# A change to a kernel

A Trainium2 kernel in raw Bass. Each change is traced through the code before it is run; then its result is given, and at the end why.

## The inputs

The reference program's inputs, by name, type and shape:

~~~text
L0_attn_x: float32 [2, 1024, 128]
L0_attn_Wq: float32 [128, 128]
L0_attn_bq: float32 [128]
L0_attn_Wk: float32 [128, 1024]
L0_attn_bk: float32 [1024]
L0_attn_Wv: float32 [128, 1024]
L0_attn_bv: float32 [1024]
L0_attn_Wo: float32 [1024, 128]
L0_attn_bo: float32 [128]
L0_attn_Wc: float32 [8, 64]
L0_ffn_group_centroids: float32 [8, 128]
L0_ffn_expert_centroids: float32 [32, 128]
L0_ffn_bias: float32 [32]
L0_ffn_wg: float32 [32, 128, 256]
L0_ffn_wu: float32 [32, 128, 256]
L0_ffn_wd: float32 [32, 256, 128]
L0_ffn_sg: float32 [128, 256]
L0_ffn_su: float32 [128, 256]
L0_ffn_sd: float32 [256, 128]
~~~

## The kernel

This version passes the check below. Parts that the changes do not touch are left out, as marked.

~~~python
from contextlib import ExitStack
import concourse.bass as bass
from concourse import mybir
F32 = mybir.dt.float32
F32R = mybir.dt.float32r
BF16 = mybir.dt.bfloat16
U32 = mybir.dt.uint32
I32 = mybir.dt.int32
ALU = mybir.AluOpType
ACT = mybir.ActivationFunctionType
AX = mybir.AxisListType
P = 128
B, T, D = 2, 1024, 128
NT = B * T // P
HT = T // P
E, G, K = 32, 8, 4
EG = E // G
KG = G // 2
HID = 256
HC = HID // P
CAP = int(B * T / E * K * 1.25)
PAIR = 2 * CAP
PT = PAIR // P
NPAIR = E // 2
SLOTS = E * CAP
SKIP = 2 * SLOTS
NH, LAT, HD = 16, 64, 8
HG = 4
NG = NH // HG
RW = 32
R0 = 2
VW = LAT + 1
SCALE = 1.0 / 8.0
NEG = -1.0e30
C_ID, C_TRI, C_CS, C_CT, C_I8, C_I32 = 0, 128, 256, 384, 512, 520
C_SQ, C_LQ, C_SK, C_LK, C_S2, C_L2, C_EPS, C_ONE, C_N = 552, 553, 554, 555, 556, 557, 558, 560, 688
ROWS = [(i, c, min(512, (i + 1) * P) if c == 0 else (i - 3) * P) for i in range(HT) for c in range(1 + i // 4)]
NS = 2 * len(ROWS)
CHUNKS = [(j, j * P, 512 - j * P, 0) for j in range(4)] + \
         [(j, max(512, j * P), 1024 - max(512, j * P), 1) for j in range(8)]
NC = len(CHUNKS)
SLOT = HG * NC
def s_steps_at(n):
    return range(3 * (n - 4) // 4, 3 * (n - 3) // 4) if 4 <= n < 36 else range(0)
def program(nc, x, Wq, bq, WkT, bk, Wv, bv, Wo, bo, WcT, gcen, ecen, ebias, wg, wu, wd, sg, su, sd, consts, out):
    xbuf = nc.dram_tensor("xbuf", [SLOTS, D], F32).ap()
    ybuf = nc.dram_tensor("ybuf", [SLOTS, D], F32).ap()
    x_t = x.rearrange("b (n p) d -> p (b n) d", p=P)
    out_t = out.rearrange("b (n p) d -> p (b n) d", p=P)
    with ExitStack() as ctx:
        def sb(name, shape, dt=F32):
            return ctx.enter_context(nc.sbuf_tensor(name, shape, dt))
        def sem(name):
            return ctx.enter_context(nc.semaphore(name))
        PS = ctx.enter_context(nc.psum_tensor("PS", [P, 8, 512], F32))
        def flat(b0, n):
            return PS[:, b0:b0 + n, :].rearrange("p b n -> p (b n)")
# ... lines 58 to 65 left out
        xnT = sb("xnT", [P, NT * P])
        cen = sb("cen", [G + E, D])
        cenn = sb("cenn", [G + E, D])
        cenT = sb("cenT", [P, G + E])
# ... lines 70 to 78 left out
        rn = sb("rn", [P, HT])
        gs = sb("gs", [P, HT, G])
        es = sb("es", [P, HT, E])
# ... lines 82 to 102 left out
        yg = sb("yg", [P, HT, K, D])
# ... lines 104 to 126 left out
        M = sb("M", [P, HT, HG, RW])
        pT = sb("pT", [P, 4, 512])
        rec = sb("rec", [P, 2, 4, 1])
        area_o = sb("area_o", [P, HT * NH * LAT])
        area_v = sb("area_v", [P, HT * NH * VW + P - VW])
        def parts(area, first, *shapes):
            views, at = [], first
            for shape, pattern, sizes in shapes:
                v = area[:, at:at + shape]
                views.append(v.rearrange(pattern, **sizes) if pattern else v)
                at += shape
            assert at <= area.shape[1]
            return views
# ... lines 140 to 144 left out
        xeT0, xeT1 = parts(area_o, 4 * HC * 512, *[(PAIR, None, None)] * 2)
        xeT = [xeT0, xeT1]
        rows = (PAIR, "p (t d) -> p t d", dict(d=D))
        yo0, yo1, oh = parts(area_o, 4 * HC * 512 + 2 * PAIR, rows, rows, (HT * K * E, "p (n e) -> p n e", dict(e=E)))
        yo = [yo0, yo1]
        wkT, = parts(area_o, 0, (NH * LAT, None, None))
        wide = (2 * HID, "p (a n) -> p a n", dict(a=2))
        deep = (2 * HC * D, "p (a c n) -> p a c n", dict(a=2, c=HC))
        wgt0, wgt1, wut0, wut1, wdt0, wdt1, xe0, xe1, pc, geq = parts(
            area_v, 0, wide, wide, wide, wide, deep, deep, rows, rows,
            (HT * K * E, "p (n e) -> p n e", dict(e=E)), (HT * K * G, "p (n e) -> p n e", dict(e=G)))
        wgt, wut, wdt, xe = [wgt0, wgt1], [wut0, wut1], [wdt0, wdt1], [xe0, xe1]
        yT = parts(area_v, 0, (T, None, None), (T, None, None))
        s_const = sem("s_const")
        s_x = sem("s_x")
        s_cen = sem("s_cen")
# ... lines 161 to 164 left out
        s_dve = sem("s_dve")
# ... lines 166 to 176 left out
        xnT_ready = sem("xnT_ready")
        nrm_ready = sem("nrm_ready")
        sc_ready = sem("sc_ready")
        sel_ready = sem("sel_ready")
        gd_ready = sem("gd_ready")
        ge_ready = sem("ge_ready")
        cum_ready = sem("cum_ready")
        slot_ready = sem("slot_ready")
        scat = sem("scat")
# ... lines 186 to 208 left out
        qk_split = sem("qk_split")
# ... lines 210 to 214 left out
        qc_ready = sem("qc_ready")
        st_ready = sem("st_ready")
        exp_done = sem("exp_done")
        pv_done = sem("pv_done")
# ... lines 219 to 222 left out
        wo_ps = sem("wo_ps")
# ... lines 224 to 227 left out
        N_W = 13 * 16
# ... lines 229 to 322 left out
        def _(act):
            act.wait_ge(s_const, 16)
            act.wait_ge(s_cen, 48)
            nc.scalar.activation(cenn[:], cen[:], ACT.Square, accum_out=csq[:, 0:1]).then_inc(s_act, 1)
            act.wait_ge(s_act, 1)
            nc.scalar.activation(csq[:, 1:2], csq[:, 0:1], ACT.Sqrt).then_inc(s_cn, 1)
            def ln(r, H, norms):
                act.wait_ge(ln_stat, r + 1)
                nc.scalar.activation(std[:], mv[:, :, 1], ACT.Sqrt, bias=cst[:, C_EPS:C_EPS + 1]).then_inc(ln_std, 1)
                for q in range(2):
                    act.wait_ge(xnT_ps, 2 * r + q + 1)
                    nc.scalar.activation(xnT[:, H * T + 512 * q:H * T + 512 * q + 512], PS[:, q, :], ACT.Copy)\
                        .then_inc(xnT_ready, 1)
                if norms:
                    for t in range(HT):
                        act.wait_ge(xn_ready, HT * r + t + 1)
                        ins = nc.scalar.activation(sqj[:], xn[:, H * HT + t, :], ACT.Square,
                                                   accum_out=ssq[:, t:t + 1])
                        ins.then_inc(s_act, 1)
                        n_act[0] += 1
                        act.wait_ge(s_act, n_act[0])
                    nc.scalar.activation(nrm[:, H, :], ssq[:], ACT.Sqrt).then_inc(nrm_ready, 1)
            n_act = [1]
            def gates(f):
                act.wait_ge(gd_ready, f + 1)
                nc.scalar.activation(ge[:, f % 2], gd[:, f % 2], ACT.Exp).then_inc(ge_ready, 1)
            def shared(L):
                for q in range(4):
                    for c in range(HC):
                        n = 8 * L + 2 * q + c
                        act.wait_ge(sh_gu, n + 1)
                        if n >= 4:
                            act.wait_ge(sh_h, n - 3)
                        nc.scalar.activation(sil[q % 2][:, c, :], PS[:, 2 + c, :], ACT.Silu).then_inc(sh_sil, 1)
            def experts(L):
                with act.Fori(0, NPAIR // 2) as it:
                    for j in range(2):
                        act.wait_ge(xeT_ps, it * 2 + (NPAIR * L + j + 1))
                        nc.scalar.activation(xeT[j][:], flat(0, 2)[:, 0:PAIR], ACT.Copy).then_inc(xeT_sb, 1)
                        for a in range(2):
                            for c in range(HC):
                                act.wait_ge(gu_ready, it * 8 + (4 * NPAIR * L + 4 * j + 2 * a + c + 1))
                                act.wait_ge(h_ready, it * 8 + (4 * NPAIR * L + 4 * j + 2 * a + c + 1))
                                nc.scalar.activation(sil[a][:, c, 0:CAP], PS[:, 2 + c, 0:CAP], ACT.Silu)\
                                    .then_inc(sil_ready, 1)
            def qk_round(Gi):
                for q, col in ((0, C_SQ), (1, C_SK)):
                    act.wait_ge(qk_ps, 2 * Gi + q + 1)
                    if Gi and q == 0:
                        act.wait_ge(qc_ready, Gi)
                    if Gi and q == 1:
                        act.wait_ge(kz_ready, 16 * HG * Gi)
                    nc.scalar.activation((Qn, Kn)[q][:], flat(2 * q, 2), ACT.Identity,
                                         scale=cst[:, col:col + 1]).then_inc(tq_ready, 1)
            def attention(b):
                for j in range(HT):
                    act.wait_ge(v_ps, HT * b + j + 1)
                    nc.scalar.activation(vs[:, j, 0:8, 0:LAT], PS[:, 2 * (j % 2), :].rearrange("p (h l) -> p h l", l=LAT),
                                         ACT.Copy).then_inc(v_a, 1)
                qk_round(NG * b)
                for g in range(NG):
                    Gi = NG * b + g
                    for n in range(SLOT):
                        N = SLOT * Gi + n
                        if n == 1 and g + 1 < NG:
                            qk_round(Gi + 1)
                        w = CHUNKS[n % NC][2]
                        act.wait_ge(st_ready, N + 1)
                        if N >= 4:
                            act.wait_ge(pv_done, N - 3)
                        nc.scalar.activation(pT[:, N % 4, 0:w], PS[:, 4 + N % 2, 0:w], ACT.Exp).then_inc(exp_done, 1)
                for i in range(HT):
                    n = HT * b + i
                    act.wait_ge(yt_ps, n + 1)
                    if n >= 2:
                        act.wait_ge(wo_ps, n - 1)
                    nc.scalar.activation(yT[i % 2][:, 0:512], PS[:, 2 * (i % 2), :], ACT.Copy).then_inc(yt_a, 1)
            ln(0, 0, True)
            ln(1, 1, True)
            gates(0)
            gates(1)
            shared(0)
            experts(0)
            ln(2, 0, False)
            attention(0)
            ln(3, 0, True)
            gates(2)
            ln(4, 1, False)
            attention(1)
            ln(5, 1, True)
            gates(3)
            shared(1)
            experts(1)
        @block.vector
        def _(dve):
            n_dve = [0]
            def link(ins):
                n_dve[0] += 1
                ins.then_inc(s_dve, 1)
                dve.wait_ge(s_dve, n_dve[0])
# ... lines 423 to 466 left out
            def ln(r, H):
                t0 = H * HT
                for t in range(HT):
                    ins = nc.vector.bn_stats(st[:, t, :], xs[:, t0 + t, :])
                link(ins)
                for t in range(HT):
                    ins = nc.vector.bn_aggr(mv[:, t, :], st[:, t, :])
                ins.then_inc(ln_stat, 1)
                dve.wait_ge(ln_std, r + 1)
                link(nc.vector.reciprocal(rstd[:], std[:]))
                if r >= 2:
                    dve.wait_ge(scat, 32 * 16 * {2: 1, 3: 1, 4: 2, 5: 2}[r])
                for t in range(HT):
                    ts(xn[:, t0 + t, :], xs[:, t0 + t, :], mv[:, t, 0:1], rstd[:, t:t + 1], ALU.subtract, ALU.mult)\
                        .then_inc(xn_ready, 1)
            def route(f, H):
                dve.wait_ge(nrm_ready, f + 1)
                link(ts(rn[:], nrm[:, H, :], 1e-12, None, ALU.max))
                link(nc.vector.reciprocal(rn[:], rn[:]))
                dve.wait_ge(sc_ready, f + 1)
                sc = PS[:, 6, 0:HT * (G + E)].rearrange("p (t n) -> p t n", n=G + E)
                tt(gs[:], sc[:, :, 0:G], rn[:].unsqueeze(2).broadcast_to([P, HT, G]), ALU.mult)
                link(tt(es[:], sc[:, :, G:G + E], rn[:].unsqueeze(2).broadcast_to([P, HT, E]), ALU.mult))
                link(tt(es[:], es[:], ebb[:].unsqueeze(1).broadcast_to([P, HT, E]), ALU.add))
                for t in range(HT):
                    ins = nc.vector.max(v8[:, t, :], gs[:, t, :])
                link(ins)
                for t in range(HT):
                    ins = nc.vector.max_index(i8[:, t, :], v8[:, t, :], gs[:, t, :])
                link(ins)
                link(nc.vector.tensor_copy(idf[:], i8[:, :, 0:KG]))
                link(tt(geq[:], cst[:, C_I8:C_I8 + G].unsqueeze(1).broadcast_to([P, HT * KG, G]),
                        idf[:].rearrange("p t k -> p (t k)").unsqueeze(2).broadcast_to([P, HT * KG, G]), ALU.is_equal))
                link(nc.vector.tensor_reduce(gm[:], geq[:].rearrange("p (t k) g -> p t g k", k=KG), AX.X, ALU.add))
                ts(pen[:], gm[:], 1.0e9, -1.0e9, ALU.mult, ALU.add)
                gmf = gm[:].rearrange("p t g -> p (t g)").unsqueeze(2).broadcast_to([P, HT * G, EG])
                pnf = pen[:].rearrange("p t g -> p (t g)").unsqueeze(2).broadcast_to([P, HT * G, EG])
                mkf = mk[:].rearrange("p t (g e) -> p (t g) e", e=EG)
                link(tt(mkf, es[:].rearrange("p t (g e) -> p (t g) e", e=EG), gmf, ALU.mult))
                link(tt(mkf, mkf, pnf, ALU.add))
                for t in range(HT):
                    ins = nc.vector.max(v8[:, t, :], mk[:, t, :])
                link(ins)
                tt(gd[:, H], v8[:, :, 0:K], v8[:, :, 0:1].broadcast_to([P, HT, K]), ALU.subtract).then_inc(gd_ready, 1)
                for t in range(HT):
                    ins = nc.vector.max_index(i8[:, t, :], v8[:, t, :], mk[:, t, :])
                link(ins)
                link(nc.vector.tensor_copy(eif[:], i8[:, :, 0:K]))
                link(tt(oh[:], cst[:, C_I32:C_I32 + E].unsqueeze(1).broadcast_to([P, HT * K, E]),
                        eif[:].rearrange("p t k -> p (t k)").unsqueeze(2).broadcast_to([P, HT * K, E]), ALU.is_equal))
                with nc.allow_low_precision("zeros and ones"):
                    nc.vector.tensor_reduce(sel[:, H * HT:H * HT + HT, :], oh[:].rearrange("p (t k) e -> p t e k", k=K),
                                            AX.X, ALU.add).then_inc(sel_ready, 1)
                dve.wait_ge(ge_ready, f + 1)
                link(nc.vector.tensor_reduce(gsum[:], ge[:, H], AX.X, ALU.add))
                link(nc.vector.reciprocal(gsum[:], gsum[:]))
                tt(ge[:, H], ge[:, H], gsum[:].unsqueeze(2).broadcast_to([P, HT, K]), ALU.mult)
                dve.wait_ge(cum_ready, f + 1)
                cnt = PS[:, 7, H * HT * E:(H + 1) * HT * E].rearrange("p (t e) -> p t e", e=E)
                link(tt(pc[:].rearrange("p (t k) e -> p t k e", k=K), oh[:].rearrange("p (t k) e -> p t k e", k=K),
                        cnt.unsqueeze(2).broadcast_to([P, HT, K, E]), ALU.mult))
                link(nc.vector.tensor_reduce(pos[:], pc[:], AX.X, ALU.add))
                ts(over[:], pos[:], float(CAP), float(SKIP), ALU.is_gt, ALU.mult)
                ts(keep[:], pos[:], float(CAP), 0.5, ALU.is_le, ALU.mult)
                link(ts(pos[:], pos[:], float(CAP), -1.0, ALU.min, ALU.add))
                link(stt(slf[:], eif[:].rearrange("p t k -> p (t k)"), float(CAP), pos[:], ALU.mult, ALU.add))
                nc.vector.tensor_copy(gidx[:, H, :], slf[:])
                link(tt(gate[:, H, :], ge[:, H].rearrange("p t k -> p (t k)"), keep[:], ALU.mult))
                tt(sidx[:, H, :], slf[:], over[:], ALU.add).then_inc(slot_ready, 1)
            def shared(L):
                for q in range(4):
                    for c in range(HC):
                        n = 8 * L + 2 * q + c
                        dve.wait_ge(sh_sil, n + 1)
                        if n >= 4:
                            dve.wait_ge(sh_y, (n - 4) // 2 + 1)
                        tt(hb[q % 2][:, c, :], sil[q % 2][:, c, :], PS[:, 4 + c, :], ALU.mult).then_inc(sh_h, 1)
                    if q:
                        shared_x(L, q - 1)
                shared_x(L, 3)
# ... lines 547 to 550 left out
            def experts(L):
                with dve.Fori(0, NPAIR // 2) as it:
                    for j in range(2):
                        for a in range(2):
                            for c in range(HC):
                                dve.wait_ge(sil_ready, it * 8 + (4 * NPAIR * L + 4 * j + 2 * a + c + 1))
                                if c == 0:
                                    dve.wait_ge(y_ps, it * 4 + (2 * NPAIR * L + 2 * j + a) + 1)
                                tt(hb[a][:, c, 0:CAP], sil[a][:, c, 0:CAP], PS[:, 4 + c, 0:CAP], ALU.mult)\
                                    .then_inc(h_ready, 1)
                        dve.wait_ge(y_out[j], it * 16 + (16 * NPAIR // 2 * L + 16))
                        for a in range(2):
                            dve.wait_ge(y_ps, it * 4 + (2 * NPAIR * L + 2 * j + a + 3))
                            ya = PS[:, 6 + a, 0:3 * D].rearrange("p (t d) -> p t d", d=D)
                            if a == 0:
                                nc.vector.tensor_copy(yo[j][:, 0:2, :], ya[:, 0:2, :])
                                nc.vector.tensor_copy(yo[j][0:64, 2, :], ya[0:64, 2, :]).then_inc(y_sb, 1)
                            else:
                                nc.vector.tensor_copy(yo[j][64:P, 2, :], ya[64:P, 0, :])
                                nc.vector.tensor_copy(yo[j][:, 3:5, :], ya[:, 1:3, :]).then_inc(y_sb, 1)
            def combine(L, H):
                for t in range(HT):
                    dve.wait_ge(gath[t], 16 * K * (2 * L + H + 1))
                    xt = xs[:, H * HT + t, :]
                    for k in range(K):
                        ins = stt(xt, yg[:, t, k, :], gate[:, H, t * K + k:t * K + k + 1], xt, ALU.mult, ALU.add)
                        if k < K - 1:
                            link(ins)
                    ins.then_inc(comb, 1)
                dve.wait_ge(comb, HT * (2 * L + H + 1))
            def qk_parts(Gi):
                for q, (dst, col) in enumerate(((Qn, C_LQ), (Kn, C_LK))):
                    dve.wait_ge(tq_ready, 2 * Gi + q + 1)
                    stt(dst[:], flat(2 * q, 2), cst[:, col:col + 1], dst[:].bitcast(F32), ALU.mult, ALU.add)\
                        .then_inc(qk_split, 1)
            def row_max(Gi, s):
                i, c, w = ROWS[s // 2]
                hp = s % 2
                dve.wait_ge(s_ready, NS * Gi + s + 1)
                nc.vector.tensor_reduce(mxp[:, i, c, 2 * hp:2 * hp + 2], PS[:, 2 * hp:2 * hp + 2, 0:w], AX.X, ALU.max)\
                    .then_inc(smax, 1)
            def max_parts(Gi):
                dve.wait_ge(smax, NS * Gi + NS)
                link(tt(mxm[:], mxp[:, :, 0, :], mxp[:, :, 1, :], ALU.max))
                if Gi:
                    dve.wait_ge(mt_ready, Gi)
                link(ts(M[:, :, :, 0].bitcast(F32R), mxm[:], -1.0, None, ALU.mult))
                stt(M[:, :, :, 1].bitcast(F32R), mxm[:], -1.0, M[:, :, :, 0], ALU.mult, ALU.subtract)\
                    .then_inc(m_ready, 1)
            def q_with_max(Gi):
                dve.wait_ge(mt_ready, Gi + 1)
                tt(Qc[Gi % 2][:], flat(0, 2), Qn[:].bitcast(F32), ALU.add).then_inc(qc_ready, 1)
            def normalise(Gi, hh, half):
                X = HG * Gi + hh
                dve.wait_ge(pv_done, SLOT * Gi + NC * hh + (4 if half == 0 else NC))
                o = PS[:, 6 + half, :].rearrange("p (t l) -> p t l", l=P)
                link(nc.vector.reciprocal(rec[:, half], o[:, :, LAT:VW]))
                h = (Gi % NG) * HG + hh
                tt(os_[:, 4 * half:4 * half + 4, h * LAT:(h + 1) * LAT], o[:, :, 0:LAT],
                   rec[:, half].broadcast_to([P, 4, LAT]), ALU.mult).then_inc(norm_done, 1)
            def attention(b):
                nc.vector.memset(area_v[:, HT * NH * VW:], 0.0)
                nc.vector.memset(vs[:, :, :, LAT:VW], 1.0)
                for j in range(HT):
                    dve.wait_ge(v_ps, HT * b + j + 1)
                    nc.vector.tensor_copy(vs[:, j, 8:16, 0:LAT],
                                          PS[:, 2 * (j % 2) + 1, :].rearrange("p (h l) -> p h l", l=LAT)).then_inc(v_d, 1)
                qk_parts(NG * b)
                for s in range(NS):
                    row_max(NG * b, s)
                max_parts(NG * b)
                q_with_max(NG * b)
                for g in range(NG):
                    Gi = NG * b + g
                    for n in range(SLOT):
                        if n % NC == 6:
                            normalise(Gi, n // NC, 0)
                        if n % NC == 2 and n > NC:
                            normalise(Gi, n // NC - 1, 1)
                        if g + 1 < NG:
                            if n == 2:
                                qk_parts(Gi + 1)
                            for s in s_steps_at(n):
                                row_max(Gi + 1, s)
                            if n == 36:
                                max_parts(Gi + 1)
                            if n == 39:
                                q_with_max(Gi + 1)
                    normalise(Gi, HG - 1, 1)
                for i in range(HT):
                    n = HT * b + i
                    dve.wait_ge(yt_ps, n + 1)
                    if n >= 2:
                        dve.wait_ge(wo_ps, n - 1)
                    nc.vector.tensor_copy(yT[i % 2][:, 512:1024], PS[:, 2 * (i % 2) + 1, :]).then_inc(yt_d, 1)
                    if i:
                        add_x(b, i - 1)
                add_x(b, HT - 1)
                dve.wait_ge(wo_x, HT * (b + 1))
            def add_x(b, i):
                dve.wait_ge(wo_ps, HT * b + i + 1)
                xt = xs[:, HT * b + i, :]
                tt(xt, PS[:, 6 + i % 2, 0:D], xt, ALU.add).then_inc(wo_x, 1)
            dve.wait_ge(s_x, 64)
            ln(0, 0)
            ln(1, 1)
            route(0, 0)
            route(1, 1)
            fold()
            shared(0)
            experts(0)
            combine(0, 0)
            ln(2, 0)
            attention(0)
            combine(0, 1)
            ln(3, 0)
            route(2, 0)
            ln(4, 1)
            attention(1)
            ln(5, 1)
            route(3, 1)
            shared(1)
            experts(1)
            combine(1, 0)
            combine(1, 1)
        @block.tensor
        def _(pe):
            mm = nc.tensor.matmul
            def ln(r, H):
                for q in range(2):
                    for t in range(4):
                        tile = 4 * q + t
                        pe.wait_ge(xn_ready, HT * r + tile + 1)
                        ins = nc.tensor.transpose(PS[:, q, t * P:(t + 1) * P], xn[:, H * HT + tile, :], ident)
                    ins.then_inc(xnT_ps, 1)
            def scores(r, H):
                pe.wait_ge(xnT_ready, 2 * r + 2)
                for t in range(HT):
                    c0 = (H * HT + t) * P
                    ins = mm(PS[:, 6, t * (G + E):(t + 1) * (G + E)], xnT[:, c0:c0 + P], cenT[:], start=True, stop=True)
                ins.then_inc(sc_ready, 1)
            def counts(f, H):
                pe.wait_ge(sel_ready, f + 1)
                t0, t1 = H * HT, H * HT + HT
                def cols(a, b):
                    return PS[:, 7, a * E:b * E]
                for j in range(t1 - 1):
                    a = max(j + 1, t0)
                    mm(cols(a, t1).rearrange("p (t e) -> p t e", e=E), onesb[:],
                       sel[:, j:j + 1, :].broadcast_to([P, t1 - a, E]), start=(j == 0), stop=False, skip_group_check=True)
                mm(cols(t0, t1), trib[:], sel[:, t0:t1, :].rearrange("p t e -> p (t e)"), start=False, stop=True,
                   skip_group_check=True).then_inc(cum_ready, 1)
            def shared(L):
                def down(q):
                    pe.wait_ge(sh_h, 8 * L + 2 * q + 2)
                    if q >= 2:
                        pe.wait_ge(sh_x, 4 * L + q - 1)
                    for c in range(HC):
                        for t in range(4):
                            ins = mm(PS[:, 6 + q % 2, t * D:(t + 1) * D], hb[q % 2][:, c, t * P:(t + 1) * P], sdw[:, c, :],
                                     start=(c == 0 and t == 0), stop=(c == HC - 1), skip_group_check=True)
                    ins.then_inc(sh_y, 1)
                for q in range(4):
                    for c in range(HC):
                        n = 8 * L + 2 * q + c
                        if q:
                            pe.wait_ge(sh_h, n - 1)
                        rhs = xnT[:, 512 * q:512 * q + 512]
                        mm(PS[:, 2 + c, :], sgw[:, c * P:(c + 1) * P], rhs, start=True, stop=True)
                        mm(PS[:, 4 + c, :], suw[:, c * P:(c + 1) * P], rhs, start=True, stop=True).then_inc(sh_gu, 1)
                    if q:
                        down(q - 1)
                down(3)
            def experts(L):
                pe.wait_ge(sh_x, 4 * L + 4)
                with pe.Fori(0, NPAIR // 2) as it:
                    for j in range(2):
                        pe.wait_ge(x_in[j], it * 16 + (16 * NPAIR // 2 * L + 16))
                        for t in range(PT):
                            ins = nc.tensor.transpose(flat(0, 2)[:, t * P:(t + 1) * P], xe[j][:, t, :], ident)
                        ins.then_inc(xeT_ps, 1)
                        pe.wait_ge(w_in[j], it * 64 + (64 * NPAIR // 2 * L + 64))
                        pe.wait_ge(xeT_sb, it * 2 + (NPAIR * L + j + 1))
                        for a in range(2):
                            gate_up(L, it, j, a)
                            if a:
                                down(L, it, j, 0)
                        down(L, it, j, 1)
# ... lines 739 to 760 left out
            def values(b):
                for j in range(HT):
                    if j >= 2:
                        pe.wait_ge(v_a, HT * b + j - 1)
                        pe.wait_ge(v_d, HT * b + j - 1)
                    for c in range(2):
                        ins = mm(PS[:, 2 * (j % 2) + c, :], xnT[:, (HT * b + j) * P:(HT * b + j + 1) * P],
                                 wv_in[:, 512 * c:512 * c + 512], start=True, stop=True)
                    ins.then_inc(v_ps, 1)
                pe.wait_ge(v_a, HT * (b + 1))
                pe.wait_ge(v_d, HT * (b + 1))
            def qk(Gi):
                b, g = Gi // NG, Gi % NG
                if Gi % NG:
                    pe.wait_ge(qc_ready, Gi)
                gc = slice(g * HG * RW, (g + 1) * HG * RW)
                for q, (w, bias) in enumerate(((wqx, bqx), (wkx, bkx))):
                    for c in range(2):
                        o = PS[:, 2 * q + c, :]
                        mm(o, w[:].rearrange("p h r -> p (h r)")[:, gc], xnT[:, b * T + 512 * c:b * T + 512 * c + 512],
                           start=True, stop=False)
                        ins = mm(o, bias[:, gc], ones2[:], start=False, stop=True)
                    ins.then_inc(qk_ps, 1)
            def s_rows(Gi, s):
                i, c, w = ROWS[s // 2]
                hp = s % 2
                if s == 0:
                    pe.wait_ge(qk_split, 2 * Gi + 2)
                    pe.wait_ge(kz_ready, 16 * HG * (Gi + 1))
                if s >= 2:
                    pe.wait_ge(smax, NS * Gi + s - 1)
                diag = c == i // 4
                for hh in range(2):
                    o = PS[:, 2 * hp + hh, 0:w]
                    ins = mm(o, Qn[:, i * P:(i + 1) * P], Kz[Gi % 2][:, 2 * hp + hh, 512 * c:512 * c + w],
                             start=True, stop=not diag)
                    if diag:
                        ins = mm(o[:, w - P:w], identb[:], causS[:], start=False, stop=True)
                ins.then_inc(s_ready, 1)
            def max_rows(Gi):
                pe.wait_ge(m_ready, Gi + 1)
                for i in range(HT):
                    ins = nc.tensor.transpose(flat(0, 2)[:, i * P:(i + 1) * P], M[:, i].rearrange("p h r -> p (h r)"), ident)
                ins.then_inc(mt_ready, 1)
            def s_cols(Gi, n):
                N = SLOT * Gi + n
                j, t0, w, _ = CHUNKS[n % NC]
                if N >= 2:
                    pe.wait_ge(exp_done, N - 1)
                diag = t0 == j * P
                o = PS[:, 4 + N % 2, 0:w]
                ins = mm(o, Kz[Gi % 2][:, n // NC, j * P:(j + 1) * P], Qc[Gi % 2][:, t0:t0 + w], start=True, stop=not diag)
                if diag:
                    ins = mm(o[:, 0:P], identb[:], causT[:], start=False, stop=True)
                ins.then_inc(st_ready, 1)
            def pv(Gi, n):
                N = SLOT * Gi + n
                j, t0, w, half = CHUNKS[n % NC]
                X = HG * Gi + n // NC
                first = n % NC == (0 if half == 0 else 4)
                if first and X:
                    pe.wait_ge(norm_done, 2 * X - 1 + half)
                pe.wait_ge(exp_done, N + 1)
                h = (Gi % NG) * HG + n // NC
                for k in range(w // P):
                    i = t0 // P + k
                    ins = mm(PS[:, 6 + half, (i % 4) * P:(i % 4 + 1) * P], pT[:, N % 4, k * P:(k + 1) * P],
                             area_v[:, (j * NH + h) * VW:(j * NH + h) * VW + P],
                             start=(first and k == 0), stop=(i == j), skip_group_check=True)
                ins.then_inc(pv_done, 1)
            def attention(b):
                values(b)
                qk(NG * b)
                for s in range(NS):
                    s_rows(NG * b, s)
                max_rows(NG * b)
                for g in range(NG):
                    Gi = NG * b + g
                    pe.wait_ge(qc_ready, Gi + 1)
                    for n in range(SLOT):
                        s_cols(Gi, n)
                        if n >= 2:
                            pv(Gi, n - 2)
                        if g + 1 < NG:
                            if n == 0:
                                qk(Gi + 1)
                            for s in s_steps_at(n):
                                s_rows(Gi + 1, s)
                            if n == 38:
                                max_rows(Gi + 1)
                    pv(Gi, SLOT - 2)
                    pv(Gi, SLOT - 1)
                pe.wait_ge(norm_done, 2 * NH * (b + 1))
                for i in range(HT):
                    n = HT * b + i
                    if i >= 2:
                        pe.wait_ge(yt_a, n - 1)
                        pe.wait_ge(yt_d, n - 1)
                    for c in range(8):
                        ins = nc.tensor.transpose(flat(2 * (i % 2), 2)[:, c * P:(c + 1) * P], os_[:, i, c * P:(c + 1) * P], ident)
                    ins.then_inc(yt_ps, 1)
                    if i:
                        out_proj(b, i - 1)
                out_proj(b, HT - 1)
                pe.wait_ge(wo_x, HT * (b + 1))
            def out_proj(b, i):
# ... lines 867 to 873 left out
                for c in range(8):
                    ins = mm(o, yT[i % 2][:, c * P:(c + 1) * P], wo_in[:, c, :], start=False, stop=(c == 7))
                ins.then_inc(wo_ps, 1)
            pe.wait_ge(s_const, 16)
            pe.wait_ge(s_cst, 1)
            pe.wait_ge(s_cnn, 1)
            nc.tensor.transpose(PS[:, 6, 0:G + E], cenn[:], ident[0:G + E, 0:G + E]).then_inc(s_ct, 1)
            pe.wait_ge(s_w, N_W)
            pe.wait_ge(s_ctc, 1)
            ln(0, 0)
            scores(0, 0)
            ln(1, 1)
            pe.wait_ge(sel_ready, 1)
            scores(1, 1)
            counts(0, 0)
            counts(1, 1)
            pe.wait_ge(slot_ready, 2)
            wc2 = wcT[:].rearrange("p a d -> p (a d)")
            for c in range(8):
# ... lines 893 to 900 left out
            experts(0)
            ln(2, 0)
            pe.wait_ge(xnT_ready, 6)
            attention(0)
            ln(3, 0)
            scores(3, 0)
            counts(2, 0)
            pe.wait_ge(xnT_ready, 8)
            pe.wait_ge(slot_ready, 3)
            ln(4, 1)
            pe.wait_ge(xnT_ready, 10)
            attention(1)
            ln(5, 1)
            scores(5, 1)
            counts(3, 1)
            pe.wait_ge(slot_ready, 4)
            shared(1)
            experts(1)
_INS = ['L0_attn_x', 'L0_attn_Wq', 'L0_attn_bq', 'L0_attn_Wk', 'L0_attn_bk', 'L0_attn_Wv', 'L0_attn_bv', 'L0_attn_Wo',
# ... lines 920 to 952 left out
def kernel(**inputs):
# ... lines 954 to 960 left out
    for name in _INS:
        a = _np.ascontiguousarray(laid.get(name, inputs[name]))
        arrays[f"in_{name}_dram"] = a
        args.append(nc.dram_tensor(f"in_{name}_dram", a.shape, _mybir.dt.from_np(a.dtype), kind="ExternalInput").ap())
    arrays["in_consts_dram"] = shape_constants()
    args.append(nc.dram_tensor("in_consts_dram", (P, C_N), _mybir.dt.float32, kind="ExternalInput").ap())
    args.append(nc.dram_tensor("out_0_dram", (B, T, D), _mybir.dt.float32, kind="ExternalOutput").ap())
# ... lines 968 to 971 left out
~~~

## The check

Each version is built for the chip and then run in the instruction-level simulator with its race detector on. The run must end, and the outputs must be finite and agree with the reference within bounds. A version can fail by a data race, a semaphore race, a deadlock, NaN or inf, wrong values, a read of memory that it has not written, or a refusal by the build. The simulator fills memory that was never written with NaN and refuses most reads of bytes that still belong to an earlier tile.

## Change 1, to the kernel above

~~~diff
--- before.py
+++ after.py
@@ -40,8 +40,11 @@
          [(j, max(512, j * P), 1024 - max(512, j * P), 1) for j in range(8)]
 NC = len(CHUNKS)
 SLOT = HG * NC
-def s_steps_at(n):
-    return range(3 * (n - 4) // 4, 3 * (n - 3) // 4) if 4 <= n < 36 else range(0)
+AT_QK, AT_SPLIT, AT_LN, AT_TR, AT_SC, AT_READ, AT_CNT, AT_S0 = 0, 2, 3, 10, 14, 16, 16, 18
+AT_MAX, AT_MT, AT_QC = AT_S0 + NS, AT_S0 + NS + 2, AT_S0 + NS + 3
+G_COMB, G_LN1, G_LN0, G_ROUTE = 0, 1, NG, NG + 1
+def score_bank(f):
+    return 2 if f == 2 else 6
 def program(nc, x, Wq, bq, WkT, bk, Wv, bv, Wo, bo, WcT, gcen, ecen, ebias, wg, wu, wd, sg, su, sd, consts, out):
     xbuf = nc.dram_tensor("xbuf", [SLOTS, D], F32).ap()
     ybuf = nc.dram_tensor("ybuf", [SLOTS, D], F32).ap()
@@ -177,6 +180,7 @@
         xnT_ready = sem("xnT_ready")
         nrm_ready = sem("nrm_ready")
         sc_ready = sem("sc_ready")
+        sc_read = sem("sc_read")
         sel_ready = sem("sel_ready")
         gd_ready = sem("gd_ready")
         ge_ready = sem("ge_ready")
@@ -326,9 +330,10 @@
             nc.scalar.activation(cenn[:], cen[:], ACT.Square, accum_out=csq[:, 0:1]).then_inc(s_act, 1)
             act.wait_ge(s_act, 1)
             nc.scalar.activation(csq[:, 1:2], csq[:, 0:1], ACT.Sqrt).then_inc(s_cn, 1)
-            def ln(r, H, norms):
+            def ln_std_dev(r):
                 act.wait_ge(ln_stat, r + 1)
                 nc.scalar.activation(std[:], mv[:, :, 1], ACT.Sqrt, bias=cst[:, C_EPS:C_EPS + 1]).then_inc(ln_std, 1)
+            def ln_scaled(r, H, norms):
                 for q in range(2):
                     act.wait_ge(xnT_ps, 2 * r + q + 1)
                     nc.scalar.activation(xnT[:, H * T + 512 * q:H * T + 512 * q + 512], PS[:, q, :], ACT.Copy)\
@@ -374,42 +379,56 @@
                         act.wait_ge(kz_ready, 16 * HG * Gi)
                     nc.scalar.activation((Qn, Kn)[q][:], flat(2 * q, 2), ACT.Identity,
                                          scale=cst[:, col:col + 1]).then_inc(tq_ready, 1)
-            def attention(b):
+            def values(b):
+                if b:
+                    act.wait_ge(wo_ps, HT)
                 for j in range(HT):
                     act.wait_ge(v_ps, HT * b + j + 1)
                     nc.scalar.activation(vs[:, j, 0:8, 0:LAT], PS[:, 2 * (j % 2), :].rearrange("p (h l) -> p h l", l=LAT),
                                          ACT.Copy).then_inc(v_a, 1)
-                qk_round(NG * b)
-                for g in range(NG):
-                    Gi = NG * b + g
-                    for n in range(SLOT):
-                        N = SLOT * Gi + n
-                        if n == 1 and g + 1 < NG:
-                            qk_round(Gi + 1)
-                        w = CHUNKS[n % NC][2]
-                        act.wait_ge(st_ready, N + 1)
-                        if N >= 4:
-                            act.wait_ge(pv_done, N - 3)
-                        nc.scalar.activation(pT[:, N % 4, 0:w], PS[:, 4 + N % 2, 0:w], ACT.Exp).then_inc(exp_done, 1)
+            def heads(Gi):
+                for n in range(SLOT):
+                    N = SLOT * Gi + n
+                    if n == AT_QK + 1 and Gi + 1 < B * NG:
+                        qk_round(Gi + 1)
+                    if n == AT_TR + 1 and Gi == G_LN1:
+                        ln_scaled(3, 1, False)
+                    if n == AT_TR + 1 and Gi == G_LN0:
+                        ln_scaled(4, 0, True)
+                    if n == AT_LN + 1 and Gi in (G_LN1, G_LN0):
+                        ln_std_dev({G_LN1: 3, G_LN0: 4}[Gi])
+                    if n == AT_S0 and Gi == G_ROUTE:
+                        gates(2)
+                    w = CHUNKS[n % NC][2]
+                    act.wait_ge(st_ready, N + 1)
+                    if N >= 4:
+                        act.wait_ge(pv_done, N - 3)
+                    nc.scalar.activation(pT[:, N % 4, 0:w], PS[:, 4 + N % 2, 0:w], ACT.Exp).then_inc(exp_done, 1)
+            def out_rows(b):
                 for i in range(HT):
                     n = HT * b + i
                     act.wait_ge(yt_ps, n + 1)
                     if n >= 2:
                         act.wait_ge(wo_ps, n - 1)
                     nc.scalar.activation(yT[i % 2][:, 0:512], PS[:, 2 * (i % 2), :], ACT.Copy).then_inc(yt_a, 1)
-            ln(0, 0, True)
-            ln(1, 1, True)
+            for r, H, norms in ((0, 0, True), (1, 1, True)):
+                ln_std_dev(r)
+                ln_scaled(r, H, norms)
             gates(0)
             gates(1)
             shared(0)
             experts(0)
-            ln(2, 0, False)
-            attention(0)
-            ln(3, 0, True)
-            gates(2)
-            ln(4, 1, False)
-            attention(1)
-            ln(5, 1, True)
+            ln_std_dev(2)
+            ln_scaled(2, 0, False)
+            for b in range(B):
+                values(b)
+                if b == 0:
+                    qk_round(0)
+                for g in range(NG):
+                    heads(NG * b + g)
+                out_rows(b)
+            ln_std_dev(5)
+            ln_scaled(5, 1, True)
             gates(3)
             shared(1)
             experts(1)
@@ -475,18 +494,21 @@
                 dve.wait_ge(ln_std, r + 1)
                 link(nc.vector.reciprocal(rstd[:], std[:]))
                 if r >= 2:
-                    dve.wait_ge(scat, 32 * 16 * {2: 1, 3: 1, 4: 2, 5: 2}[r])
+                    dve.wait_ge(scat, 64 * 16)
                 for t in range(HT):
                     ts(xn[:, t0 + t, :], xs[:, t0 + t, :], mv[:, t, 0:1], rstd[:, t:t + 1], ALU.subtract, ALU.mult)\
                         .then_inc(xn_ready, 1)
-            def route(f, H):
+            def route_scores(f, H):
+                bank = score_bank(f)
                 dve.wait_ge(nrm_ready, f + 1)
                 link(ts(rn[:], nrm[:, H, :], 1e-12, None, ALU.max))
                 link(nc.vector.reciprocal(rn[:], rn[:]))
                 dve.wait_ge(sc_ready, f + 1)
-                sc = PS[:, 6, 0:HT * (G + E)].rearrange("p (t n) -> p t n", n=G + E)
-                tt(gs[:], sc[:, :, 0:G], rn[:].unsqueeze(2).broadcast_to([P, HT, G]), ALU.mult)
-                link(tt(es[:], sc[:, :, G:G + E], rn[:].unsqueeze(2).broadcast_to([P, HT, E]), ALU.mult))
+                sc = PS[:, bank, 0:HT * (G + E)].rearrange("p (t n) -> p t n", n=G + E)
+                link(tt(gs[:], sc[:, :, 0:G], rn[:].unsqueeze(2).broadcast_to([P, HT, G]), ALU.mult))
+                tt(es[:], sc[:, :, G:G + E], rn[:].unsqueeze(2).broadcast_to([P, HT, E]), ALU.mult).then_inc(sc_read, 1)
+            def route_choice(f, H):
+                dve.wait_ge(sc_read, f + 1)
                 link(tt(es[:], es[:], ebb[:].unsqueeze(1).broadcast_to([P, HT, E]), ALU.add))
                 for t in range(HT):
                     ins = nc.vector.max(v8[:, t, :], gs[:, t, :])
@@ -517,12 +539,13 @@
                 with nc.allow_low_precision("zeros and ones"):
                     nc.vector.tensor_reduce(sel[:, H * HT:H * HT + HT, :], oh[:].rearrange("p (t k) e -> p t e k", k=K),
                                             AX.X, ALU.add).then_inc(sel_ready, 1)
+            def route_slots(f, H):
                 dve.wait_ge(ge_ready, f + 1)
                 link(nc.vector.tensor_reduce(gsum[:], ge[:, H], AX.X, ALU.add))
                 link(nc.vector.reciprocal(gsum[:], gsum[:]))
                 tt(ge[:, H], ge[:, H], gsum[:].unsqueeze(2).broadcast_to([P, HT, K]), ALU.mult)
                 dve.wait_ge(cum_ready, f + 1)
-                cnt = PS[:, 7, H * HT * E:(H + 1) * HT * E].rearrange("p (t e) -> p t e", e=E)
+                cnt = PS[:, score_bank(f) + 1, H * HT * E:(H + 1) * HT * E].rearrange("p (t e) -> p t e", e=E)
                 link(tt(pc[:].rearrange("p (t k) e -> p t k e", k=K), oh[:].rearrange("p (t k) e -> p t k e", k=K),
                         cnt.unsqueeze(2).broadcast_to([P, HT, K, E]), ALU.mult))
                 link(nc.vector.tensor_reduce(pos[:], pc[:], AX.X, ALU.add))
@@ -608,35 +631,45 @@
                 h = (Gi % NG) * HG + hh
                 tt(os_[:, 4 * half:4 * half + 4, h * LAT:(h + 1) * LAT], o[:, :, 0:LAT],
                    rec[:, half].broadcast_to([P, 4, LAT]), ALU.mult).then_inc(norm_done, 1)
-            def attention(b):
+            def values(b):
+                if b:
+                    dve.wait_ge(wo_ps, HT)
                 nc.vector.memset(area_v[:, HT * NH * VW:], 0.0)
                 nc.vector.memset(vs[:, :, :, LAT:VW], 1.0)
                 for j in range(HT):
                     dve.wait_ge(v_ps, HT * b + j + 1)
                     nc.vector.tensor_copy(vs[:, j, 8:16, 0:LAT],
                                           PS[:, 2 * (j % 2) + 1, :].rearrange("p (h l) -> p h l", l=LAT)).then_inc(v_d, 1)
-                qk_parts(NG * b)
-                for s in range(NS):
-                    row_max(NG * b, s)
-                max_parts(NG * b)
-                q_with_max(NG * b)
-                for g in range(NG):
-                    Gi = NG * b + g
-                    for n in range(SLOT):
-                        if n % NC == 6:
-                            normalise(Gi, n // NC, 0)
-                        if n % NC == 2 and n > NC:
-                            normalise(Gi, n // NC - 1, 1)
-                        if g + 1 < NG:
-                            if n == 2:
-                                qk_parts(Gi + 1)
-                            for s in s_steps_at(n):
-                                row_max(Gi + 1, s)
-                            if n == 36:
-                                max_parts(Gi + 1)
-                            if n == 39:
-                                q_with_max(Gi + 1)
-                    normalise(Gi, HG - 1, 1)
+            def heads(Gi):
+                for n in range(SLOT):
+                    if n % NC == 6:
+                        normalise(Gi, n // NC, 0)
+                    if n % NC == 2 and n > NC:
+                        normalise(Gi, n // NC - 1, 1)
+                    if Gi + 1 < B * NG:
+                        if n == AT_SPLIT:
+                            qk_parts(Gi + 1)
+                        if AT_S0 <= n < AT_MAX:
+                            row_max(Gi + 1, n - AT_S0)
+                        if n == AT_MAX:
+                            max_parts(Gi + 1)
+                        if n == AT_QC:
+                            q_with_max(Gi + 1)
+                    if n == AT_LN:
+                        if Gi == G_COMB:
+                            combine(0, 1)
+                        if Gi == G_LN1:
+                            ln(3, 1)
+                        if Gi == G_LN0:
+                            ln(4, 0)
+                        if Gi == G_ROUTE:
+                            route_choice(2, 0)
+                    if n == AT_READ and Gi == G_LN0:
+                        route_scores(2, 0)
+                    if n == AT_READ and Gi == G_ROUTE:
+                        route_slots(2, 0)
+                normalise(Gi, HG - 1, 1)
+            def out_rows(b):
                 for i in range(HT):
                     n = HT * b + i
                     dve.wait_ge(yt_ps, n + 1)
@@ -654,21 +687,28 @@
             dve.wait_ge(s_x, 64)
             ln(0, 0)
             ln(1, 1)
-            route(0, 0)
-            route(1, 1)
+            for f in range(2):
+                for step in (route_scores, route_choice, route_slots):
+                    step(f, f)
             fold()
             shared(0)
             experts(0)
             combine(0, 0)
             ln(2, 0)
-            attention(0)
-            combine(0, 1)
-            ln(3, 0)
-            route(2, 0)
-            ln(4, 1)
-            attention(1)
+            for b in range(B):
+                values(b)
+                if b == 0:
+                    qk_parts(0)
+                    for s in range(NS):
+                        row_max(0, s)
+                    max_parts(0)
+                    q_with_max(0)
+                for g in range(NG):
+                    heads(NG * b + g)
+                out_rows(b)
             ln(5, 1)
-            route(3, 1)
+            for step in (route_scores, route_choice, route_slots):
+                step(3, 1)
             shared(1)
             experts(1)
             combine(1, 0)
@@ -683,17 +723,17 @@
                         pe.wait_ge(xn_ready, HT * r + tile + 1)
                         ins = nc.tensor.transpose(PS[:, q, t * P:(t + 1) * P], xn[:, H * HT + tile, :], ident)
                     ins.then_inc(xnT_ps, 1)
-            def scores(r, H):
+            def scores(f, r, H):
                 pe.wait_ge(xnT_ready, 2 * r + 2)
                 for t in range(HT):
                     c0 = (H * HT + t) * P
-                    ins = mm(PS[:, 6, t * (G + E):(t + 1) * (G + E)], xnT[:, c0:c0 + P], cenT[:], start=True, stop=True)
+                    ins = mm(PS[:, score_bank(f), t * (G + E):(t + 1) * (G + E)], xnT[:, c0:c0 + P], cenT[:], start=True, stop=True)
                 ins.then_inc(sc_ready, 1)
             def counts(f, H):
                 pe.wait_ge(sel_ready, f + 1)
                 t0, t1 = H * HT, H * HT + HT
                 def cols(a, b):
-                    return PS[:, 7, a * E:b * E]
+                    return PS[:, score_bank(f) + 1, a * E:b * E]
                 for j in range(t1 - 1):
                     a = max(j + 1, t0)
                     mm(cols(a, t1).rearrange("p (t e) -> p t e", e=E), onesb[:],
@@ -771,8 +811,10 @@
                 pe.wait_ge(v_d, HT * (b + 1))
             def qk(Gi):
                 b, g = Gi // NG, Gi % NG
-                if Gi % NG:
+                if Gi:
                     pe.wait_ge(qc_ready, Gi)
+                if Gi == G_LN1 + 2:
+                    pe.wait_ge(xnT_ready, 8)
                 gc = slice(g * HG * RW, (g + 1) * HG * RW)
                 for q, (w, bias) in enumerate(((wqx, bqx), (wkx, bkx))):
                     for c in range(2):
@@ -785,6 +827,12 @@
                 i, c, w = ROWS[s // 2]
                 hp = s % 2
                 if s == 0:
+                    if Gi == G_LN1 + 1:
+                        pe.wait_ge(xnT_ready, 8)
+                    if Gi == G_LN0 + 1:
+                        pe.wait_ge(sc_read, 3)
+                    if Gi == G_ROUTE + 1:
+                        pe.wait_ge(slot_ready, 3)
                     pe.wait_ge(qk_split, 2 * Gi + 2)
                     pe.wait_ge(kz_ready, 16 * HG * (Gi + 1))
                 if s >= 2:
@@ -828,28 +876,30 @@
                              area_v[:, (j * NH + h) * VW:(j * NH + h) * VW + P],
                              start=(first and k == 0), stop=(i == j), skip_group_check=True)
                 ins.then_inc(pv_done, 1)
-            def attention(b):
-                values(b)
-                qk(NG * b)
-                for s in range(NS):
-                    s_rows(NG * b, s)
-                max_rows(NG * b)
-                for g in range(NG):
-                    Gi = NG * b + g
-                    pe.wait_ge(qc_ready, Gi + 1)
-                    for n in range(SLOT):
-                        s_cols(Gi, n)
-                        if n >= 2:
-                            pv(Gi, n - 2)
-                        if g + 1 < NG:
-                            if n == 0:
-                                qk(Gi + 1)
-                            for s in s_steps_at(n):
-                                s_rows(Gi + 1, s)
-                            if n == 38:
-                                max_rows(Gi + 1)
-                    pv(Gi, SLOT - 2)
-                    pv(Gi, SLOT - 1)
+            def heads(Gi):
+                pe.wait_ge(qc_ready, Gi + 1)
+                for n in range(SLOT):
+                    s_cols(Gi, n)
+                    if n >= 2:
+                        pv(Gi, n - 2)
+                    if Gi + 1 < B * NG:
+                        if n == AT_QK:
+                            qk(Gi + 1)
+                        if AT_S0 <= n < AT_MAX:
+                            s_rows(Gi + 1, n - AT_S0)
+                        if n == AT_MT:
+                            max_rows(Gi + 1)
+                    if n == AT_TR and Gi in (G_LN1, G_LN0):
+                        pe.wait_ge(qk_split, 2 * Gi + 4)
+                        ln(*{G_LN1: (3, 1), G_LN0: (4, 0)}[Gi])
+                    if n == AT_SC and Gi == G_LN0:
+                        scores(2, 4, 0)
+                    if n == AT_CNT and Gi == G_ROUTE:
+                        pe.wait_ge(qk_split, 2 * Gi + 4)
+                        counts(2, 0)
+                pv(Gi, SLOT - 2)
+                pv(Gi, SLOT - 1)
+            def out_rows(b):
                 pe.wait_ge(norm_done, 2 * NH * (b + 1))
                 for i in range(HT):
                     n = HT * b + i
@@ -881,10 +931,10 @@
             pe.wait_ge(s_w, N_W)
             pe.wait_ge(s_ctc, 1)
             ln(0, 0)
-            scores(0, 0)
+            scores(0, 0, 0)
             ln(1, 1)
-            pe.wait_ge(sel_ready, 1)
-            scores(1, 1)
+            pe.wait_ge(sc_read, 1)
+            scores(1, 1, 1)
             counts(0, 0)
             counts(1, 1)
             pe.wait_ge(slot_ready, 2)
@@ -901,17 +951,18 @@
             experts(0)
             ln(2, 0)
             pe.wait_ge(xnT_ready, 6)
-            attention(0)
-            ln(3, 0)
-            scores(3, 0)
-            counts(2, 0)
-            pe.wait_ge(xnT_ready, 8)
-            pe.wait_ge(slot_ready, 3)
-            ln(4, 1)
-            pe.wait_ge(xnT_ready, 10)
-            attention(1)
+            for b in range(B):
+                values(b)
+                if b == 0:
+                    qk(0)
+                    for s in range(NS):
+                        s_rows(0, s)
+                    max_rows(0)
+                for g in range(NG):
+                    heads(NG * b + g)
+                out_rows(b)
             ln(5, 1)
-            scores(5, 1)
+            scores(3, 5, 1)
             counts(3, 1)
             pe.wait_ge(slot_ready, 4)
             shared(1)
~~~

### Trace

**Step 1. The diff, hunk by hunk.**
- Constants: `s_steps_at` goes. With HT=8, ROWS has 4·1+4·2=12 entries, so NS=24, NC=12, SLOT=48. AT_S0=18, AT_MAX=42, AT_MT=44, AT_QC=45. G_COMB=0, G_LN1=1, G_LN0=4, G_ROUTE=5. `score_bank(2)`=2, otherwise 6.
- New semaphore `sc_read`.
- ScalarE: `ln` is split into `ln_std_dev` and `ln_scaled`. `heads` calls these and `gates(2)` at n=4, 11 and 18. `values` gains a wait on `wo_ps`.
- VectorE: the `scat` wait becomes 64·16. `route` is split into `route_scores`, `route_choice` and `route_slots`. `heads` takes `combine(0, 1)`, `ln(3, 1)`, `ln(4, 0)` and the three pieces of route 2.
- TensorE: `scores` and `counts` use `score_bank`. New waits stand in `qk` and `s_rows`. `heads` takes ln, scores and counts. Round 4 of Q/K is built inside Gi=3.
- The area layout (`area_o`, `area_v` and their parts) is not in any hunk.

**Step 2. The `scat` wait and xn.** Does `ln(4, 0)` overwrite xn half 0 before its scatter has read it? `dve.wait_ge(scat, 64 * 16)` covers both first-layer scatters, and the third needs `slot_ready` 3, which comes after ln 4. H=1 is rewritten at r=3 and r=5, both after that same count. This closes. The scatter body is left out.

**Step 3. Layer-norm counts.** The order is now r=0,1,2,3(H=1),4(H=0),5(H=1) on all three engines. `xn_ready` reaches 8r+8, `xnT_ps` 2r+2 and `xnT_ready` 2r+2. Norms are taken for r=0,1,4,5, so `nrm_ready` is 3 after r=4, which matches `route_scores(2, 0)`'s wait for f+1=3. This closes.

**Step 4. Banks 0 and 1 in ln at n=10.** Q of round Gi+1 was written at n=0 and is read by ScalarE and then by `qk_parts`. PE has `pe.wait_ge(qk_split, 2 * Gi + 4)`, the count for both parts of round Gi+1. The transposed rows are read by ScalarE. `s_rows(2, 0)` waits for `xnT_ready` 8, and `s_rows(5, 0)` waits for `sc_read` 3, which follows scores gated by `xnT_ready` 10. This closes.

**Step 5. Banks 2 and 3 for route 2.** Scores take 8·40=320 columns of bank 2 at n=14 of Gi=4. K there was released by `qk_split` 12, waited at n=10. VectorE reads at n=16 and increments `sc_read`; `s_rows(5, 0)` at n=18 waits for 3. Counts take 256 columns of bank 3 at n=16 of Gi=5 after `qk_split` 14, and `s_rows(6, 0)` waits for `slot_ready` 3. This closes.

**Step 6. Do the inserted waits form a cycle?** In Gi=4, VectorE at n=3 waits on `ln_std`. ScalarE gives it at n=4, after exps 0..3. These need `pv_done` up to N-3, that is pv 0, whose `norm_done` 2X-1 is already met. PE at n=10 waits on `xn_ready`, which VectorE gives in its n=3.

In Gi=5, VectorE at n=16 waits on `ge_ready` 3 from ScalarE's n=18. ScalarE needs exps up to 17 and thus pv up to 13. pv 12 needs head 20's half 0, normalised at VectorE n=6. PE's counts at n=16 need `sel_ready` 3, given at VectorE n=3. No cycle exists in the printed streams. The queue order of the kz, gather and scatter DMAs is left out.

**Step 7. The round carried across out_rows.** `q_with_max(4)` reads banks 0 and 1 at n=45 of Gi=3, and then PE's out_rows writes bank 0. PE waits for `norm_done` 32, given by VectorE's last `normalise`, which is later on that queue. The Trainium skill's PSUM page calls the VectorE queue strict FIFO, and a linked reciprocal stands between. `values(1)` overwrites the yT region of `area_v`; `wo_ps` 8 guards it on both writers. This closes.

**Step 8. Where do the moved routing steps keep their scratch?** `route_choice(2, 0)` now runs at n=3 of Gi=5, in the middle of attention on b=1. It writes `geq`, a part of `area_v`.

CAP=320 and PAIR=640. The offsets are four wide parts of 512 = 2048, two deep parts of 512 to 3072, and xe0 and xe1 of 640 each to 4352. Then pc takes 8·4·32=1024, at 4352..5375, and geq takes 8·4·8=256, at 5376..5631.

What else lives there? PE's pv reads `area_v[:, (j * NH + h) * VW:(j * NH + h) * VW + P]`. For j=5 and h=4 the start is (80+4)·65=5460, so it reads 5460..5587. That lies wholly inside geq. It is V of batch 1, written in `values(1)` and needed through Gi=7.

**Step 9. Is the geq write ordered with that read?** In Gi=5, head 4 is n=0..11. CHUNKS index 9 has j=5, so pv(5, 9) is the reader. Its wait is `exp_done` N+1. The half-1 first chunk, n=4, waits for `norm_done` 2·20=40, given by the last normalise of Gi=4, before `route_choice`.

The next `norm_done` is 41, given at VectorE n=6 after the route work, and only pv(5, 12) waits for it. ScalarE's exps 0..9 wait on `st_ready` and `pv_done`, never on a VectorE result of n=3. Its `gates(2)` comes at n=18. Nothing in the printed code puts the geq write before pv(5, 9) or after it. This is a read/write race on SBUF.

**Step 10. The other scratch.** `pc` in `route_slots` at n=16 of Gi=5 writes 4352..5375, V tiles j=4 and j=5, which pv for later heads reads. For j=4, h=6 the start is 70·65=4550, again inside. `pc`'s write lands on live V too.

`oh` lies in `area_o` at 4096+1280+1280=6656..7679. `area_o` is sized HT·NH·LAT=8192, like os_. The line defining os_ is left out, so that overlap stays unproven.

Even with lucky timing, V for later heads would hold zeros, ones and counts, so the values would be wrong too.

**Step 11. Weighing.** The ordering waits around PSUM and the layer norms hold. The scratch in `area_v` was free only outside the attentions, and moving the routing into Gi=5 puts it on live V. The unordered pair (geq write, pv read) exists on every schedule, so the race detector should report it before outputs are compared. Wrong values come second. A hang through the unseen DMA queue order is a smaller possibility. The forecast is a data race.

Verdict before the run: it fails with a data race (chance of passing: 4 in 100).

### Result

The version failed with a data race.

~~~text
RaceCondition: Single-core race (core 0)
READ(area_v) without proper synchronization with prior op WRITE(area_v) which is DVE instruction #811, but this READ is only synchronized with DVE instructions through #790.
Prior Instruction I-4027 : DVE TensorTensor wait:S[s_dve]>=172 out=[dt.float32@area_v_set+5376:[[8383, 128], [1, 256]]] in=[dt.float32@cst_set+512:[[688, 128], [0, 32], [1, 8]], dt.float32@idf_set:[[32, 128], [1, 32], [0, 8]]] op=AluOpType.is_equal  update:S[s_dve]++1
Current Instruction I-7745 :  PE Matmult wait:S[exp_done]>=250 out=[dt.float32@PS_set+3712:[[4096, 128], [1, 128]]] in=[dt.float32@area_v_set+5460:[[8383, 128], [1, 128]], dt.float32@pT_set+512:[[2048, 128], [1, 128]]] start_tensor_calc=False stop_tensor_calc=True tile_size=(128, 128) tile_position=(0, 0) 
~~~

## Trying a fix

Steps 8 to 10 found it: DVE #811 writes `geq` from column 5376 inside attention, while the matmul with `exp_done` 250 reads V at 5460. The scratch needs bytes idle then; `yg` lies likely idle between `combine(0, 1)` and the second-layer gathers, so `geq`, `pc` and `oh` move there.

~~~diff
--- before.py
+++ after.py
@@ -149,12 +149,14 @@
         xeT = [xeT0, xeT1]
         rows = (PAIR, "p (t d) -> p t d", dict(d=D))
-        yo0, yo1, oh = parts(area_o, 4 * HC * 512 + 2 * PAIR, rows, rows, (HT * K * E, "p (n e) -> p n e", dict(e=E)))
+        yo0, yo1 = parts(area_o, 4 * HC * 512 + 2 * PAIR, rows, rows)
+        oh, pc, geq = parts(
+            yg[:].rearrange("p t k d -> p (t k d)"), 0, (HT * K * E, "p (n e) -> p n e", dict(e=E)),
+            (HT * K * E, "p (n e) -> p n e", dict(e=E)), (HT * K * G, "p (n e) -> p n e", dict(e=G)))
         yo = [yo0, yo1]
         wkT, = parts(area_o, 0, (NH * LAT, None, None))
         wide = (2 * HID, "p (a n) -> p a n", dict(a=2))
         deep = (2 * HC * D, "p (a c n) -> p a c n", dict(a=2, c=HC))
-        wgt0, wgt1, wut0, wut1, wdt0, wdt1, xe0, xe1, pc, geq = parts(
-            area_v, 0, wide, wide, wide, wide, deep, deep, rows, rows,
-            (HT * K * E, "p (n e) -> p n e", dict(e=E)), (HT * K * G, "p (n e) -> p n e", dict(e=G)))
+        wgt0, wgt1, wut0, wut1, wdt0, wdt1, xe0, xe1 = parts(
+            area_v, 0, wide, wide, wide, wide, deep, deep, rows, rows)
         wgt, wut, wdt, xe = [wgt0, wgt1], [wut0, wut1], [wdt0, wdt1], [xe0, xe1]
         yT = parts(area_v, 0, (T, None, None), (T, None, None))
~~~

The three views take 1024 + 1024 + 256 = 2304 of the 4096 columns of `yg`, with no new allocation. `combine(0, 1)` has waited for its gathers, and `slot_ready` follows the last use of the scratch in each route. No semaphore count moves. The risks are a left-out user of `yg`, a gather whose wait does not cover the routing, and a later race that this one hid. The printed order supports a pass. Chance of passing: 77 in 100.

The patched version passed the check.

The run confirms that nothing still races with the routing scratch; it was not run on a chip. The patch cures the fault by moving the views off live V, with no added wait and all of the change's overlap kept. That `yg` lies idle rests on left-out gather code, a guess the pass supports. Moving `oh` was not tested alone, so its need is not proven.

## Why change 1 failed

A scratch view carved from a shared area may be written only while no other view of those bytes is live, and between engines that order must come from waits. PE's `sel_ready` 3 is waited for only at n=16, after `pv(5, 9)` is issued at n=11.

In the kernel before, `route(2, 0)` ran between the two attentions, and PE's `pe.wait_ge(slot_ready, 3)` before `attention(1)` kept it off live V.

A chip would be harmed: the code overwrites V that is still needed, and the Trainium skill's architecture overview calls unsynchronised access to the same memory a real hazard.

The trace in hindsight. The forecast was right. Steps 8 and 9 decided it, down to the write offset, the read offset and the reader.

Step 6 is false in "that is pv 0": the exp at n=3 of Gi=4 has N=195 and waits for `pv_done` 192, so that wait needs only the last pv of Gi=3. The absence of a cycle there stands.

Step 8 is false in "needed through Gi=7" for the `geq` range: 5376..5631 is last read by h=6 at j=5 (start 5590), in Gi=5. The `pc` range is needed through Gi=7.

Step 10's `pc` fault is gone in the patched version. Its `oh` doubt rested on the left-out `os_` line; `oh` moved too. Steps 2 and 6 leaned on left-out DMA code; the pass of the patched version speaks for their closures.

To carry over. When a phase is moved to run inside another, list every scratch view it writes that is carved from a shared area, compute the offsets, and compare them with what the host phase keeps live there, even if no hunk touches the layout.
